# A change to a kernel

A Trainium2 kernel in raw Bass. Each change is traced through the code before it is run; then its result is given, and at the end why.

## The inputs

From the reference program:

~~~python
kernel_name = 'mk_early_fusion_d1_tok_img1024_r4_a06761'
~~~

The reference program's inputs, by name, type and shape:

~~~text
x: float32 [16, 3, 96, 96]
txt: float32 [16, 77, 256]
L0_tok_ln1_g: float32 [768]
L0_tok_ln1_b: float32 [768]
L0_tok_W_proj: float32 [768, 256]
L0_tok_b_proj: float32 [256]
L0_tok_ln2_g: float32 [256]
L0_tok_ln2_b: float32 [256]
L0_tok_cls_token: float32 [1, 1, 256]
L0_tok_pos_emb: float32 [1, 37, 256]
L0_attn_w_attn: float32 [768, 256]
L0_attn_w_proj: float32 [256, 256]
L0_ffn_gate_w: float32 [256, 8]
L0_ffn_w1: float32 [8, 256, 1024]
L0_ffn_b1: float32 [8, 1024]
L0_ffn_w2: float32 [8, 1024, 256]
L0_ffn_b2: float32 [8, 256]
~~~

## The kernel

This version passes the check below. Parts that the changes do not touch are left out, as marked.

~~~python
from contextlib import ExitStack
import concourse.bass as bass
from concourse import mybir
ALU = mybir.AluOpType
ACT = mybir.ActivationFunctionType
AX = mybir.AxisListType
F32 = mybir.dt.float32
BF16 = mybir.dt.bfloat16
F32R = mybir.dt.float32r
I32 = mybir.dt.int32
U32 = mybir.dt.uint32
LN_EPS = 1e-5
MASKED = -1e30
def loop_by(unroll, eng, count, step):
    rest = count % unroll
    for n in range(unroll + rest):
        step(n, n % unroll)
    with eng.Fori(1, count // unroll) as i:
        for n in range(rest, rest + unroll):
            step(unroll * i + n, n % unroll)
def fusion_program(nc, x, txt, ln1_g, ln1_b, w_patch, b_patch, ln2_g, ln2_b, cls_token, pos_emb,
                   w_attn, w_proj, gate_w, w1, b1, w2, b2, out):
    B, C, HH, _ = x.shape
    S, E = txt.shape[1:]
    PS = 16
    G = HH // PS
    T = 1 + G * G + S
    R = B * G
    PD = C * PS * PS
    PC = PD // 128
    EC = E // 128
    H, DK = 16, E // 16
    X, _, F = w1.shape
    FC = F // 128
# ... lines 35 to 38 left out
    RES = E
    NOBODY = 1 << 20
    RING = 4
    PIECES = 3
# ... lines 43 to 50 stand in the diff
            return ctx.enter_context(nc.sbuf_tensor(name, shape, dt))
        def sem(name):
            return ctx.enter_context(nc.semaphore(name))
        experts = sb("experts", [128, X, FC * E])
        w2_sb = experts[:, :, :].rearrange("p e (c d) -> p e c d", c=FC)
# ... lines 56 to 58 left out
        rows = rows_room[0:T, 0:B * E].rearrange("p (b n) -> p b n", b=B)
        w2_last = rows_room[:, 0:FC * E].rearrange("p (c d) -> p c d", c=FC)
        def carver(room):
            taken = [0]
            def carve(width):
                taken[0] += width
# ... lines 65 to 90 stand in the diff
        v_pad = carve(2 * H * 2 * DK).rearrange("p (s g u d) -> p s g u d", s=2, g=H // 2, u=4)[0:T]
        q_sb = carve(EC * T).rearrange("p (c t) -> p c t", c=EC)
        k_pair = carve(2 * EC * T).rearrange("p (c v t) -> p c v t", c=EC, v=2)
        rsum = carve(EC * T)
        oT = carve(EC * T).rearrange("p (k t) -> p k t", k=EC)
        x2 = carve(4 * E).rearrange("p (s n) -> p s n", s=2)[0:T]
        x2T = carve(EC * T).rearrange("p (k t) -> p k t", k=EC)
        carve = carver(work[:, :])
        in_slot = carve(B * SLOT // 2).bitcast(BF16).rearrange("p (b s) -> p b s", b=B)[0:T]
        tagged = carve(B * (2 + PIECES) * NBLK // 2).bitcast(BF16)\
            .rearrange("p (b f k) -> p b f k", b=B, f=2 + PIECES)[0:T]
        carve = carver(work[:, :])
        actT = carve(2 * F).rearrange("p (s c t) -> p s c t", s=2, c=FC)
        blk_out = carve(2 * E).rearrange("p (s n) -> p s n", s=2)
        blkT = carve(2 * E).rearrange("p (s c t) -> p s c t", s=2, c=EC)
        blk_in = carve(RING * 2 * E).rearrange("p (s n) -> p s n", s=RING)
# ... lines 107 to 111 left out
        w_attnT = attn_w[:, 0:EC * 3 * E].rearrange("p (k n) -> p k n", k=EC)
        w_projT = attn_w[:, EC * 3 * E:].rearrange("p (k n) -> p k n", k=EC)
# ... lines 114 to 116 left out
        ident = sb("ident", [128, 128])
        ident_bf = sb("ident_bf", [T, T], BF16)
        mask_bf = sb("mask_bf", [T, HG, T], BF16)
        before = sb("before", [T, T], BF16)
        ones_bf = sb("ones_bf", [T, T], BF16)
        head_of = sb("head_of", [128, H // EC])
        in_pair = sb("in_pair", [128, 2])
# ... lines 124 to 130 stand in the diff
        prs = sb("prs", [R, G, 2])
        zmv = sb("zmv", [R, G, 2])
        zrs = sb("zrs", [R, G, 2])
        six1 = sb("six1", [T, B, 6])
        six2 = sb("six2", [T, 2, 6])
        mv1 = sb("mv1", [T, B, 2])
        rs1 = sb("rs1", [T, B, 2])
        mv2 = sb("mv2", [T, 2, 2])
        rs2 = sb("rs2", [T, 2, 2])
# ... lines 140 to 172 left out
        blk_ex = sb("blk_ex", [1, NBLK], I32)
        ones_f = sb("ones_f", [T, X])
        unused = sb("unused", [1, 1])
# ... lines 176 to 190 stand in the diff
        st_out = [sem("st_out0"), sem("st_out1")]
        pool_const = sem("pool_const")
        pool_chain = sem("pool_chain")
        cls_done = sem("cls_done")
        v_zero = sem("v_zero")
# ... lines 196 to 198 left out
        px_rstd = sem("px_rstd")
        px_norm = sem("px_norm")
        px_T = sem("px_T")
        px_Tcopied = sem("px_Tcopied")
# ... lines 203 to 209 stand in the diff
        pz_pool = sem("pz_pool")
        p_chain = sem("p_chain")
        pz_chain = sem("pz_chain")
        posb_done = sem("posb_done")
        wT_ps = sem("wT_ps")
        wT_copied = sem("wT_copied")
        ln1_chain = sem("ln1_chain")
        ln1_stats = sem("ln1_stats")
        ln1_pool = sem("ln1_pool")
        xn_scaled = sem("xn_scaled")
        xn_ready = sem("xn_ready")
# ... lines 221 to 241 left out
        ln2_pool = sem("ln2_pool")
        ln2_rstd = sem("ln2_rstd")
        x2n_ready = sem("x2n_ready")
# ... lines 245 to 273 left out
        y_biased = sem("y_biased")
        blk_done = sem("blk_done")
        LN1_EARLY, PEELED = 2, 4
# ... lines 277 to 283 stand in the diff
            with eng.Fori(2, B // 2 - 1) as i:
                step(2 * i, 0)
                step(2 * i + 1, 1)
            for s in range(B - 2, B + 2):
                step(s, s % 2)
        def tag(eng, first, last):
# ... lines 290 to 301 stand in the diff
            return isinstance(index, int) and index < least
        block = ctx.enter_context(nc.Block())
        @block.sync
        def _(sp):
            xv = x.rearrange("b c (h p) w -> c b h (p w)", p=PS)
# ... lines 307 to 317 stand in the diff
            sp.dma_start(cls_pos[:, 1, :], pos_emb[0, 0:1, :]).then_inc(ld_cls, 16)
            sp.dma_start(gate_sb[:, :, :], gate_w.rearrange("(k p) x -> p k x", p=128)).then_inc(ld_const, 16)
            sp.dma_start(b1_nat[:, :], b1.rearrange("x (c p) -> (x c) p", p=128)).then_inc(ld_const, 16)
# ... lines 321 to 336 stand in the diff
                sp.wait_ge(x2n_ready, b + 1)
                sp.dma_start(token_rows[bass.ds(b * T, T), :], x2[:, par, :]).then_inc(st_x2[par], 16)
            loop_by(2, sp, B - 1, keep)
            keep(B - 1, (B - 1) % 2)
            sp.wait_ge(proj_ps, B)
            sp.dma_start(b2_bc, b2.partition_broadcast(128)).then_inc(ld_b2, 16)
            sp.wait_ge(pv_ps, B)
            sp.wait_ge(blk_ex_done, 1)
            for k in range(NBLK):
                e = sp.value_load(blk_ex[0:1, k:k + 1], min_val=0, max_val=X - 1)
                if k >= RING:
                    sp.wait_ge(hid_ps, 2 * (k - RING + 1))
                sp.dma_start(w1_now[:, k % RING], w1[bass.ds(e, 1)].rearrange("e (k p) f -> p (e k) f", p=128))\
                    .then_inc(ld_w1[k % RING], 16)
        @block.gpsimd
        def _(pool):
            pool.memset(ident[:, :], 0.0).then_inc(pool_chain, 1)
            pool.memset(ident_bf[:, :], 0.0).then_inc(pool_chain, 1)
            pool.memset(mask_bf[:, :, :], 0.0).then_inc(pool_chain, 1)
            pool.memset(before[:, :], 1.0).then_inc(pool_chain, 1)
# ... lines 357 to 363 stand in the diff
            pool.wait_ge(pool_chain, 5)
            pool.affine_select(out=ident[:, :], in_=ident[:, :], compare_op=ALU.not_equal, fill=1.0,
                               base=0, pattern=[[-1, 128]], channel_multiplier=1).then_inc(pool_const, 1)
            pool.affine_select(out=ident_bf[:, :], in_=ident_bf[:, :], compare_op=ALU.not_equal, fill=1.0,
                               base=0, pattern=[[-1, T]], channel_multiplier=1).then_inc(pool_const, 1)
            pool.affine_select(out=mask_bf[:, :, :], in_=mask_bf[:, :, :], compare_op=ALU.is_ge, fill=MASKED,
                               base=0, pattern=[[0, HG], [-1, T]], channel_multiplier=1).then_inc(pool_const, 1)
            pool.affine_select(out=before[:, :], in_=before[:, :], compare_op=ALU.is_gt, fill=0.0,
                               base=0, pattern=[[1, T]], channel_multiplier=-1).then_inc(pool_const, 1)
            pool.affine_select(out=head_of[:, :], in_=head_of[:, :], compare_op=ALU.is_ge, fill=0.0,
                               base=0, pattern=[[-DK, H // EC]], channel_multiplier=1).then_inc(pool_chain, 1)
            pool.wait_ge(pool_chain, 6)
            pool.affine_select(out=head_of[:, :], in_=head_of[:, :], compare_op=ALU.is_ge, fill=0.0,
                               base=DK - 1, pattern=[[DK, H // EC]], channel_multiplier=-1).then_inc(pool_const, 1)
            pool.iota(expert_no[:, :], pattern=[[1, X]], base=0, channel_multiplier=0,
                      allow_small_or_imprecise_dtypes=True).then_inc(pool_const, 1)
            pool.iota(filled[:, :], pattern=[[SLOT, NFULL]], base=0, channel_multiplier=0,
                      allow_small_or_imprecise_dtypes=True).then_inc(pool_const, 1)
            pool.iota(blk_no[:, :], pattern=[[1, NBLK]], base=0, channel_multiplier=0,
                      allow_small_or_imprecise_dtypes=True).then_inc(pool_const, 1)
            pool.iota(slot_no[:, :], pattern=[[1, SLOT]], base=0, channel_multiplier=0,
                      allow_small_or_imprecise_dtypes=True).then_inc(pool_const, 1)
            pool.iota(tags[:, :, 0], pattern=[[1, B]], base=1, channel_multiplier=0,
                      allow_small_or_imprecise_dtypes=True).then_inc(pool_const, 1)
            pool.iota(tags[:, :, 1], pattern=[[0, B]], base=0, channel_multiplier=1,
                      allow_small_or_imprecise_dtypes=True).then_inc(pool_const, 1)
            def rstd(mv, rs, chain, base):
# ... lines 391 to 440 stand in the diff
                if ahead is not None:
                    pool.wait_ge(xnT_ps, s + 1)
                    normalise(ahead, par)
                if isinstance(s, int) and s + LN1_EARLY < len(LN1_GROUPS):
# ... lines 445 to 451 stand in the diff
                if k >= RING:
                    pool.wait_ge(blk_done, k - RING + 1)
                pool.indirect_dma_start(
# ... lines 455 to 473 left out
                    load_block(k + RING)
                store_block(k)
            for par in range(2):
# ... lines 477 to 513 stand in the diff
            A, V, OX = bank[0], bank[1], bank[7]
            def copy_xnT(n, par):
                act.wait_ge(xnT_ps, n + 1)
                if not early(n, 2):
                    act.wait_ge(v_ps, n - 1)
                act.activation(xnT[:, par, :, :], OX[:, 0:EC * T].rearrange("p (k t) -> p k t", k=EC),
                               ACT.Copy).then_inc(xnT_copied, 1)
            def copy_q(n):
                act.wait_ge(qk_ps, n + 1)
                if not early(n, 1):
                    act.wait_ge(scores_ps, NG * n)
                act.activation(q_sb, A[:, 0:EC * T].rearrange("p (c t) -> p c t", c=EC), ACT.Copy)\
                   .then_inc(q_copied, 1)
            def copy_k(n, v):
                act.activation(k_pair[:, :, v, :], A[:, EC * T:2 * EC * T].rearrange("p (c t) -> p c t", c=EC),
                               ACT.Identity, scale=in_pair[:, v:v + 1]).then_inc(k_copied, 1)
            def copy_v(n, par):
                act.wait_ge(v_ps, n + 1)
                if not early(n, 2):
                    act.wait_ge(pv_ps, n - 1)
                act.activation(v_pad[:, par, :, 0:4:3, :],
                               V[0:T, 0:E].rearrange("p (g v d) -> p g v d", g=H // 2, v=2), ACT.Copy)\
# ... lines 536 to 542 left out
            def attention(s, par):
                f, n, m, r = entry(s), entry(s + 1), entry(s + 2), entry(s - 2)
                def copy_pT(g):
# ... lines 546 to 548 left out
                    act.activation(probsT[:, g, :, :, :],
                                   bank[2 + g][0:T, 0:HG * T].rearrange("p (c v t) -> p c v t", c=EC, v=2),
                                   ACT.Copy).then_inc(pT_copied, 1)
# ... lines 552 to 555 left out
                if r is not None:
# ... lines 557 to 559 left out
                    act.activation(x2T[:, :, :], A[:, 0:EC * T].rearrange("p (k t) -> p k t", k=EC),
                                   ACT.Copy).then_inc(x2T_copied, 1)
# ... lines 562 to 584 left out
            for n, part in enumerate((slice(0, B - 1), slice(B - 1, B))):
                act.wait_ge(l_shifted, n + 1)
                act.activation(lexp[:, part, :], lexp[:, part, :], ACT.Exp).then_inc(l_exp, 1)
            act.activation(unused[:, :], ones_f[0:1, 0:1], ACT.Gelu)
            act.wait_ge(blk_ex_done, 1)
            def upper_w2(k, e):
                for c in range(0, FC, FC // 2):
                    part = slice(c, c + FC // 2)
                    act.activation(w2_up[:, part, :], w2_sb[:, bass.ds(e, 1), part, :], ACT.Copy)\
                       .then_inc(w2_upper, 1)
            def expert(k, par, last=False):
                e = act.value_load(blk_ex[0:1, bass.ds(k, 1)], min_val=0, max_val=X - 1)
                if early(k, 1):
                    upper_w2(k, e)
                for c in range(FC):
                    if c % 4 == 0:
                        act.wait_ge(hid_ps, 2 * k + c // 4 + 1)
                        if not early(k, 2):
                            act.wait_ge(act_split, k - 1)
                    ins = act.activation(actT[:, par, c, :],
                                         bank[2 * par + c // 4][:, c % 4 * 128:(c % 4 + 1) * 128],
                                         ACT.Gelu, bias=b1T[:, bass.ds(e * FC + c, 1)])
                    if c % 4 == 3:
                        ins.then_inc(gelu_done, 1)
                if not early(k, 1) and not last:
# ... lines 610 to 613 left out
            loop_by(2, act, NBLK - 1, expert)
            expert(NBLK - 1, 1, last=True)
# ... lines 616 to 661 stand in the diff
                for k in range(EC):
                    ins = pe.transpose(OX[:, k * T:(k + 1) * T], xn[:, par, k * 128:(k + 1) * 128],
                                       ident[0:T, 0:T])
                ins.then_inc(xnT_ps, 1)
            def project_qk(n, par):
                pe.wait_ge(xnT_copied, n + 1)
                for m in range(2 * EC):
                    for k in range(EC):
                        ins = pe.matmul(A[:, m * T:(m + 1) * T], w_attnT[:, k, m * 128:(m + 1) * 128],
                                        xnT[:, par, k, :], start=(k == 0), stop=(k == EC - 1))
                ins.then_inc(qk_ps, 1)
            def project_v(n, par):
                for k in range(EC):
                    ins = pe.matmul(V[0:T, 0:E], xnT[:, par, k, :], w_attnT[:, k, 2 * E:3 * E],
                                    start=(k == 0), stop=(k == EC - 1))
                ins.then_inc(v_ps, 1)
            def mask(g):
                pe.matmul(bank[2 + g][0:T, 0:HG * T], ident_bf[:, :],
                          mask_bf[:, :, :].rearrange("p h t -> p (h t)"), start=True, stop=False)
            picks = chosen_bf[:, :, :].rearrange("p b x -> p (b x)")
            def early_ranks():
                pe.wait_ge(chosen_done, 1)
                pe.wait_ge(pT_copied, NG * B)
                pe.matmul(bank[4][0:T, 0:B * X], before[:, :], picks, start=True, stop=False)
                for d in range(1, B):
                    pe.matmul(bank[4][0:T, d * X:B * X], ones_bf[:, :], picks[:, 0:(B - d) * X],
                              start=False, stop=False)
                pe.matmul(bank[5][0:T, 0:B * X], ones_bf[:, :], picks, start=True, stop=False)\
# ... lines 690 to 699 stand in the diff
            def attention(s, par):
                f, n, m, b, r = entry(s), entry(s + 1), entry(s + 2), entry(s - 1), entry(s - 2)
                def probs_T(g):
                    pe.wait_ge(exp_done, NG * f + g + 1)
                    for i in range(HG):
                        ins = pe.transpose(bank[2 + g][0:T, i * T:(i + 1) * T], probs[:, g, i, :], ident[0:T, 0:T])
# ... lines 706 to 709 left out
                if r is not None:
                    if f is not None:
                        pe.wait_ge(k_copied, 2 * f + 2)
                    pe.wait_ge(x2n_ready, r + 1)
                    for k in range(EC):
                        ins = pe.transpose(A[:, k * T:(k + 1) * T], x2[:, par, k * 128:(k + 1) * 128],
                                           ident[0:T, 0:T])
                    ins.then_inc(x2T_ps, 1)
                if f is not None:
                    pe.wait_ge(q_copied, f + 1)
                    pe.wait_ge(k_copied, 2 * f + 2)
                    for c in range(EC):
                        for j in range(PAIRS):
                            rows_j = slice(32 * j, 32 * j + 32)
                            ins = pe.matmul(bank[2 + j][0:T, c * 2 * T:(c + 1) * 2 * T], q_sb[rows_j, c, :],
# ... lines 725 to 798 left out
            pe.matmul(bank[5][0:T, last], ones_bf[:, :], picks[:, last], start=False, stop=True).then_inc(rank_ps, 1)
# ... lines 800 to 807 left out
            tell(bank[2][:, 0:2 * NBLK], 0, 2).then_inc(tokens_ps, 1)
            pe.wait_ge(weights_tagged, 1)
            tell(bank[7][:, 0:PIECES * NBLK], 2, 2 + PIECES).then_inc(weights_ps, 1)
# ... lines 811 to 844 left out
            def down_whole(k, par):
                pe.wait_ge(w2_copied, 1)
                pe.wait_ge(y_biased, k - 1)
                for c in range(FC):
                    if c % 4 == 0:
                        pe.wait_ge(gelu_done, 2 * k + c // 4 + 1)
                    ins = pe.matmul(bank[4 + par][:, 0:E], actT[:, par, c, :], w2_last[:, c, :],
# ... lines 852 to 862 left out
            loop_by(RING, pe, NBLK - 2, turn)
# ... lines 864 to 866 left out
        def _(dve):
            patches = px.rearrange("r c (p w q) -> r c w p q", p=PS, w=G)
            def patch_stats(w):
                for c in range(C):
                    if w == 0:
                        dve.wait_ge(ld_x[c], 16)
                    ins = dve.bn_stats(px_six[:, w, c, :], patches[:, c, w])
                ins.then_inc(p_chain, 1)
                dve.wait_ge(p_chain, w + 1)
                dve.bn_aggr(pmv[:, w, :], px_six[:, w, :, :]).then_inc(px_stats, 1)
            def patch_norm(w):
                dve.wait_ge(px_rstd, w + 1)
# ... lines 879 to 921 stand in the diff
                dve.wait_ge(ln1_chain, n + 1)
# ... lines 923 to 934 stand in the diff
                    ins.then_inc(r_chain, 1)
                steps[0] += len(results)
                dve.wait_ge(r_chain, steps[0])
            def shift_logits(first, last):
                n = last - first
                over_x = lmax[:, first:last].unsqueeze(2).to_broadcast([T, n, X])
                lg, key = logits[:, first:last, :], lkey[:, first:last, :]
                then(dve.tensor_reduce(lmax[:, first:last], lg, AX.X, ALU.max))
                dve.tensor_tensor(lexp[:, first:last, :], lg, over_x, ALU.subtract).then_inc(l_shifted, 1)
                then(dve.tensor_tensor(key, lg, over_x, ALU.is_equal))
            def choose(first, last):
                n = last - first
                key, pick = lkey[:, first:last, :], chosen[:, first:last, :]
                then(dve.scalar_tensor_tensor(out=key, in0=key, scalar=float(-X),
                                              in1=expert_no[:, :].unsqueeze(1).to_broadcast([T, n, X]),
                                              op0=ALU.mult, op1=ALU.add))
                then(dve.tensor_reduce(lfirst[:, first:last], key, AX.X, ALU.min))
                then(dve.tensor_tensor(pick, key, lfirst[:, first:last].unsqueeze(2).to_broadcast([T, n, X]),
# ... lines 953 to 956 left out
            dve.wait_ge(pool_const, 14)
            A, V, O, OX = bank[0], bank[1], bank[6], bank[7]
            def attention(s, par):
# ... lines 960 to 964 left out
                def largest(g):
                    dve.wait_ge(scores_ps, NG * f + g + 1)
                    dve.tensor_reduce(smax[:, g, :], bank[2 + g][0:T, 0:HG * T].rearrange("p (h t) -> p h t", h=HG),
                                      AX.X, ALU.max).then_inc(max_done, 1)
                def subtract_largest(g):
# ... lines 970 to 972 left out
                    dve.tensor_tensor(probs[:, g, :, :],
                                      bank[2 + g][0:T, 0:HG * T].rearrange("p (h t) -> p h t", h=HG),
                                      smax[:, g, :].unsqueeze(2).to_broadcast([T, HG, T]),
                                      ALU.subtract).then_inc(shifted, 1)
# ... lines 977 to 999 left out
                if isinstance(s, int) and s + LN1_EARLY < len(LN1_GROUPS):
                    ln1_statistics(s + LN1_EARLY)
                if b is not None:
                    res = x2[:, 1 - par, RES:RES + E]
                    dve.wait_ge(proj_ps, b + 1)
                    if not early(b, 2):
                        dve.wait_ge(st_x2[1 - par], 8 * (b - (1 - par)))
                    dve.tensor_tensor(res, V[0:T, E:2 * E], rows[:, b, :], ALU.add).then_inc(resid_done, 1)
                    dve.wait_ge(resid_done, b + 1)
                    dve.bn_stats(six2[:, 1 - par, :], res).then_inc(ln2_chain, 1)
# ... lines 1010 to 1012 left out
                if b is not None:
                    dve.bn_aggr(mv2[:, 1 - par, :], six2[:, 1 - par, :]).then_inc(ln2_stats, 1)
                if ending:
                    choose(0, B - 1)
                if b is not None:
# ... lines 1018 to 1025 stand in the diff
            def rest_of_weight(n):
                return dve.tensor_tensor(weight[:, :], weight[:, :], tags[:, :, 2 + n], ALU.subtract)
            dve.wait_ge(logit_kept, B)
# ... lines 1029 to 1031 left out
            then(dve.tensor_reduce(lsum[:, :], lexp[:, :, :], AX.X, ALU.add))
            dve.wait_ge(rank_ps, 1)
            then(dve.tensor_reduce(count[:, :], bank[5][0:T, 0:B * X].rearrange("p (b x) -> p x b", b=B),
                                   AX.X, ALU.add),
                 dve.reciprocal(weight[:, :], lsum[:, :]))
            then(dve.tensor_tensor(many[:, :, :], count[:, :].unsqueeze(2).to_broadcast([T, X, NFULL]),
                                   filled[:, :].unsqueeze(1).to_broadcast([T, X, NFULL]), ALU.is_gt),
                 weight_piece(0))
            then(dve.tensor_reduce(nblk[:, :], many[:, :, :], AX.X, ALU.add), rest_of_weight(0))
            then(dve.tensor_tensor_scan(blk_end[:, :], ones_f[:, :], nblk[:, :], 0.0, ALU.mult, ALU.add),
                 weight_piece(1))
            then(dve.tensor_tensor(start[:, :], blk_end[:, :], nblk[:, :], ALU.subtract), rest_of_weight(1))
            then(dve.scalar_tensor_tensor(out=slot_of[:, :, :], in0=start[:, :].unsqueeze(1).to_broadcast([T, B, X]),
                                          scalar=float(SLOT),
                                          in1=bank[4][0:T, 0:B * X].rearrange("p (b x) -> p b x", b=B),
                                          op0=ALU.mult, op1=ALU.add),
                 weight_piece(2))
            then(dve.tensor_tensor(slot_of[:, :, :], slot_of[:, :, :], chosen[:, :, :], ALU.mult))
            then(dve.tensor_reduce(pos_f[:, :], slot_of[:, :, :], AX.X, ALU.add))
# ... lines 1051 to 1054 left out
            dve.tensor_tensor(in_blk[:, :, :], slot_f[:, 1, :].unsqueeze(2).to_broadcast([T, B, NBLK]),
                              blk_no[:, :].unsqueeze(1).to_broadcast([T, B, NBLK]), ALU.is_equal)\
# ... lines 1057 to 1077 left out
            dve.tensor_scalar(to_row[:, :], vacant[:, :], float(-T), None, ALU.add).then_inc(to_row_done, 1)
# ... lines 1079 to 1085 left out
            def expert_of(k, known):
                base, off = k
# ... lines 1088 to 1098 left out
            def lower_w2(k, half, e):
                part = slice(half * FC // 2, (half + 1) * FC // 2)
                dve.wait_ge(w2_upper, 2 * k + half + 1)
                dve.tensor_tensor(w2_low[:, part, :], w2_sb[:, bass.ds(e, 1), part, :],
                                  w2_up[:, part, :].bitcast(F32), ALU.subtract).then_inc(w2_split, 1)
            def finish_block(k, slot, e):
# ... lines 1105 to 1109 left out
                dve.tensor_tensor(y, bank[4 + par][:, 0:E], b2_bc[:, e, :], ALU.add).then_inc(y_biased, 1)
# ... lines 1111 to 1173 left out
~~~

## The check

Each version is built for the chip and then run in the instruction-level simulator with its race detector on. The run must end, and the outputs must be finite and agree with the reference within bounds. A version can fail by a data race, a semaphore race, a deadlock, NaN or inf, wrong values, a read of memory that it has not written, or a refusal by the build. The simulator fills memory that was never written with NaN and refuses most reads of bytes that still belong to an earlier tile. The race detector takes semaphore waits and drains, with what follows from them, as order. Queue order serves between TensorE's matmuls and transposes, except in the row-tile case below; on another engine it does not order a compute instruction's write after an earlier compute instruction's read, whatever the distance. It also counts as data races, when nothing orders them, two engines on one PSUM bank and 32-partition quadrant, reads included; two matmuls from different row tiles of one tiling mode into one bank and quadrant; and two Pool instructions in which different Q7 cores both read or both write the same 16 partitions, the cores being counted from each operand's start partition. A wait on an engine's compute instruction covers its earlier compute instructions. Most reads of SBUF or PSUM bytes last written under another tensor's name are refused, padding included.

## Change 1, to the kernel above

~~~diff
--- before.py
+++ after.py
@@ -43,8 +43,10 @@
     HG = 4
     NG = H // HG
     PAIRS = 4
+    HALF = B // 2
+    TILES = G
+    WP = G // 2
     token_rows = nc.dram_tensor("token_rows", [B * T, 2 * E], F32)
-    patch_rows = nc.dram_tensor("patch_rows", [G, R, E], F32)
     out_rows = out.rearrange("b t d -> (b t) d")
     with ExitStack() as ctx:
         def sb(name, shape, dt=F32):
@@ -65,26 +67,25 @@
                 assert taken[0] <= room.shape[1]
                 return room[:, taken[0] - width:taken[0]]
             return carve
-        carve = carver(experts[:, 3:X, :].rearrange("p e n -> p (e n)"))
+        carve = carver(experts[:, :, :].rearrange("p e n -> p (e n)"))
         px = carve(C * PS * HH).rearrange("p (c n) -> p c n", c=C)[0:R]
         pxn = carve(2 * PD).rearrange("p (s n) -> p s n", s=2)[0:R]
+        pxT = carve(PC * G * R).rearrange("p (c u a v r) -> p c u a v r", c=PC, u=WP, a=2, v=2)
         w_patch_sb = carve(PC * E).rearrange("p (c e) -> p c e", c=PC)
         w_nat = carve(4 * EC * E).rearrange("p (n e) -> p n e", n=4 * EC)
         b1_nat = carve(128)[0:X * FC]
+        pz = carve(TILES * E).rearrange("p (s n) -> p s n", s=TILES)[0:R]
+        b_patch_bc = carve(E)[0:R]
+        ln2_g_bc = carve(E)[0:R]
+        ln2_b_bc = carve(E)[0:R]
+        pos_bc = carve(WP * E).rearrange("p (w n) -> p w n", w=WP)[0:R]
         carve = carver(w1_ring[:, :, :].rearrange("p s n -> p (s n)"))
         probs = carve(H * T).rearrange("p (j i t) -> p j i t", j=PAIRS, i=HG)[0:T]
         probsT = carve(H * T).rearrange("p (j c v t) -> p j c v t", j=PAIRS, c=EC, v=2)[0:T]
+        cls_pos = carve(2 * E).rearrange("p (s n) -> p s n", s=2)[0:1]
+        ln_rows = carve(PD // 2)[0:4]
         WORK = 5120
         work = sb("work", [128, WORK])
-        carve = carver(work[:, :])
-        pxT = carve(2 * PC * R).rearrange("p (s c r) -> p s c r", s=2, c=PC)
-        pz = carve(2 * E).rearrange("p (s n) -> p s n", s=2)[0:R]
-        b_patch_sb = carve(E)[0:1]
-        ones_row = carve(R)[0:1]
-        ln2_g_bc = carve(E)[0:R]
-        ln2_b_bc = carve(E)[0:R]
-        pos_bc = carve(G * E).rearrange("p (w n) -> p w n", w=G)[0:R]
-        cls_pos = carve(2 * E).rearrange("p (s n) -> p s n", s=2)[0:1]
         carve = carver(work[:, :])
         xn = carve(2 * E).rearrange("p (s n) -> p s n", s=2)[0:T]
         xnT = carve(2 * EC * T).rearrange("p (s k t) -> p s k t", s=2, k=EC)
@@ -124,7 +125,7 @@
         ones_pair = sb("ones_pair", [T, 2, 2 * DK])
         minus_half = sb("minus_half", [128, B])
         eps = sb("eps", [128, B])
-        pg = sb("pg", [128, 2, C, PC // C])
+        pg = sb("pg", [128, C, 2, PC // C])
         px_six = sb("px_six", [R, G, C, 6])
         pz_six = sb("pz_six", [R, G, 6])
         pmv = sb("pmv", [R, G, 2])
@@ -176,15 +177,17 @@
         bank = [ctx.enter_context(nc.psum_tensor(f"bank{i}", [128, 512], F32)) for i in range(8)]
         ld_x = [sem(f"ld_x{c}") for c in range(C)]
         ld_patch = sem("ld_patch")
+        ld_ln = sem("ld_ln")
+        pg_ps = sem("pg_ps")
+        pg_ready = sem("pg_ready")
         ld_z = sem("ld_z")
         ld_const = sem("ld_const")
         ld_nat = sem("ld_nat")
         ld_cls = sem("ld_cls")
         ld_txt = sem("ld_txt")
-        ld_tok = sem("ld_tok")
+        ld_rows = [sem("ld_rows0"), sem("ld_rows1")]
         ld_w2 = [sem(f"ld_w2_{e}") for e in range(X)]
         ld_w1 = [sem(f"ld_w1_{s}") for s in range(RING)]
-        st_patch = [sem("st_patch0"), sem("st_patch1")]
         st_x2 = [sem("st_x2_0"), sem("st_x2_1")]
         ld_blk = [sem(f"ld_blk{s}") for s in range(RING)]
         ld_b2 = sem("ld_b2")
@@ -203,7 +206,7 @@
         pz_ps = sem("pz_ps")
         pz_stats = sem("pz_stats")
         pz_rstd = sem("pz_rstd")
-        pz_normed = sem("pz_normed")
+        pz_biased = sem("pz_biased")
         pz_scaled = sem("pz_scaled")
         pz_done = sem("pz_done")
         px_pool = sem("px_pool")
@@ -277,7 +280,9 @@
         later = -(-(B - 2 * LN1_EARLY) // PEELED)
         LN1_GROUPS = [range(2 * n, 2 * n + 2) for n in range(LN1_EARLY)] + \
             [range(n, min(n + later, B)) for n in range(2 * LN1_EARLY, B, later)]
-        PATCH_LOADS = 16 * (3 * (PC // C) + 1)
+        PATCH_LOADS = 16 * (PC // C)
+        Z_LOADS = 16 * 5
+        ROW_LOADS = 16 * 2 * WP
         def attention_steps(eng, step):
             for s in range(PEELED):
                 step(s, s % 2)
@@ -290,12 +295,6 @@
             shape = [T, B, last - first, NBLK]
             return eng.tensor_tensor(tagged[:, :, first:last, :], in_blk[:, :, :].unsqueeze(2).to_broadcast(shape),
                                      tags[:, :, first:last].unsqueeze(3).to_broadcast(shape), ALU.mult)
-        def proj_scale(eng, w):
-            z = pz[:, w % 2, :]
-            eng.wait_ge(pz_normed, w + 1)
-            eng.tensor_tensor(z, z, ln2_g_bc, ALU.mult).then_inc(pz_scaled, 1)
-            eng.wait_ge(pz_scaled, w + 1)
-            eng.tensor_tensor(z, z, pos_bc[:, w, :], ALU.add).then_inc(pz_done, 1)
         def entry(n):
             return n if not isinstance(n, int) or 0 <= n < B else None
         def early(index, least):
@@ -307,11 +306,13 @@
             for c in range(C):
                 sp.dma_start(px[:, c, :], xv[c]).then_inc(ld_x[c], 16)
             sp.wait_ge(ld_patch, PATCH_LOADS)
-            for dst, vec in ((ln2_g_bc, ln2_g), (ln2_b_bc, ln2_b)):
+            for dst, vec in ((b_patch_bc, b_patch), (ln2_g_bc, ln2_g), (ln2_b_bc, ln2_b)):
                 sp.dma_start(dst, vec.partition_broadcast(R)).then_inc(ld_z, 16)
-            pos_v = pos_emb[0, 1:1 + G * G, :].rearrange("(a h w) e -> a h (w e)", a=1, w=G)
-            sp.dma_start(pos_bc.rearrange("r w e -> r (w e)"), pos_v.to_broadcast([B, G, G * E]))\
-               .then_inc(ld_z, 16)
+            pos_v = pos_emb[0:1, 1:1 + G * G, :].rearrange("a (h u v) e -> v a h u e", u=WP, v=2)
+            half = HALF * G
+            for v in range(2):
+                sp.dma_start(pos_bc[v * half:(v + 1) * half, :, :], pos_v[v].to_broadcast([HALF, G, WP, E]))\
+                  .then_inc(ld_z, 16)
             sp.dma_start(w_nat[:, 0:3 * EC, :], w_attn.rearrange("(m p) e -> p m e", p=128)).then_inc(ld_nat, 16)
             sp.dma_start(w_nat[:, 3 * EC:, :], w_proj.rearrange("(m p) e -> p m e", p=128)).then_inc(ld_nat, 16)
             sp.dma_start(cls_pos[:, 0, :], cls_token[0]).then_inc(ld_cls, 16)
@@ -321,16 +322,17 @@
             sp.dma_start(rows[T - S:T, :, :], txt.rearrange("b s e -> s b e")).then_inc(ld_txt, 16)
             sp.wait_ge(cls_done, 1)
             sp.dma_start(rows[0:1, :, :], cls_pos[:, 0:1, :].to_broadcast([1, B, E])).then_inc(ld_txt, 16)
-            for w in range(G + 1):
-                if w < G:
-                    sp.wait_ge(pz_done, w + 1)
-                    sp.dma_start(patch_rows[w], pz[:, w % 2, :]).then_inc(st_patch[w % 2], 16)
-                if w >= 1:
-                    v = w - 1
-                    sp.wait_ge(st_patch[v % 2], 16 * (v // 2 + 1))
-                    sp.dma_start(rows[1 + v:2 + v + G * (G - 1):G, :, :],
-                                 patch_rows[v].rearrange("(b h) e -> h b e", b=B)).then_inc(ld_tok, 16)
-            sp.wait_ge(wT_copied, 4 * EC + 1)
+            for t in range(TILES):
+                a, u = t // WP, t % WP
+                sp.wait_ge(pz_done, t + 1)
+                for v in range(2):
+                    w = 1 + 2 * u + v
+                    sp.dma_start(rows[w:w + G * (G - 1) + 1:G, a * HALF:(a + 1) * HALF, :],
+                                 pz[v * half:(v + 1) * half, t, :].rearrange("(b h) e -> h b e", h=G))\
+                      .then_inc(ld_rows[a], 16)
+            for a in range(2):
+                sp.wait_ge(ld_rows[a], ROW_LOADS)
+            sp.wait_ge(wT_copied, 5)
             for e in range(X):
                 sp.dma_start(w2_sb[:, e], w2[e].rearrange("(c p) d -> p c d", p=128)).then_inc(ld_w2[e], 16)
             def keep(b, par):
@@ -357,7 +359,8 @@
             pool.memset(ones_bf[:, :], 1.0).then_inc(pool_const, 1)
             pool.memset(chosen_bf[:, :, :], 0.0)
             pool.memset(ones_f[:, :], 1.0)
-            pool.memset(ones_row, 1.0).then_inc(pool_const, 1)
+            pool.memset(v_pad[:, :, :, :, :], 0.0).then_inc(v_zero, 1)
+            pool.memset(ones_pair[:, :, :], 0.0).then_inc(v_zero, 1)
             pool.memset(minus_half[:, :], -0.5)
             pool.memset(eps[:, :], LN_EPS).then_inc(pool_const, 1)
             pool.memset(head_of[:, :], 1.0).then_inc(pool_chain, 1)
@@ -391,50 +394,43 @@
                 n, m, _ = mv.shape
                 pool.tensor_tensor(rs[:, :, 1], mv[:, :, 1], eps[0:n, 0:m], ALU.add).then_inc(chain, 1)
                 pool.wait_ge(chain, base + 1)
-                pool.tensor_tensor(rs[:, :, 0], rs[:, :, 1], minus_half[0:n, 0:m], ALU.pow).then_inc(chain, 1)
-                pool.wait_ge(chain, base + 2)
-                return pool.tensor_tensor(rs[:, :, 1], mv[:, :, 0], rs[:, :, 0], ALU.mult)
+                return pool.tensor_tensor(rs[:, :, 0], rs[:, :, 1], minus_half[0:n, 0:m], ALU.pow)
             def patch_rstd(w):
                 pool.wait_ge(px_stats, w + 1)
-                rstd(pmv[:, w:w + 1, :], prs[:, w:w + 1, :], px_pool, 2 * w).then_inc(px_rstd, 1)
-            patch_rstd(0)
-            patch_rstd(1)
-            for w in range(G + 2):
-                if w >= 2:
-                    pool.wait_ge(pz_stats, w - 1)
-                    rstd(zmv[:, w - 2:w - 1, :], zrs[:, w - 2:w - 1, :], pz_pool, 2 * (w - 2)).then_inc(pz_rstd, 1)
-                if w + 2 < G:
-                    patch_rstd(w + 2)
-                if w == 1:
-                    pool.wait_ge(ld_z, 16 * 3)
-                    for v in range(G):
-                        ins = pool.tensor_tensor(pos_bc[:, v, :], pos_bc[:, v, :], ln2_b_bc, ALU.add)
-                    ins.then_inc(posb_done, 1)
-                    pool.wait_ge(posb_done, 1)
-                if 2 <= w < G + 1:
-                    proj_scale(pool, w - 2)
-            for par in range(2):
-                pool.wait_ge(st_patch[par], 8 * G)
-            pool.wait_ge(ld_txt, 32)
-            pool.memset(v_pad[:, :, :, :, :], 0.0).then_inc(v_zero, 1)
-            pool.memset(ones_pair[:, :, :], 0.0).then_inc(v_zero, 1)
+                rstd(pmv[:, w:w + 1, :], prs[:, w:w + 1, :], px_pool, w).then_inc(px_rstd, 1)
+            def tile_rstd(t):
+                pool.wait_ge(pz_stats, t + 1)
+                rstd(zmv[:, t:t + 1, :], zrs[:, t:t + 1, :], pz_pool, t).then_inc(pz_rstd, 1)
+            def add_ln2_b(u):
+                pool.tensor_tensor(pos_bc[:, u, :], pos_bc[:, u, :], ln2_b_bc, ALU.add).then_inc(posb_done, 1)
+            for w in range(G - 1):
+                patch_rstd(w)
             pool.wait_ge(v_zero, 2)
             for v in range(2):
                 ins = pool.memset(ones_pair[:, v, v * DK:(v + 1) * DK], 1.0)
             ins.then_inc(v_ones, 1)
+            pool.wait_ge(ld_z, Z_LOADS)
+            add_ln2_b(0)
+            tile_rstd(0)
+            patch_rstd(G - 1)
+            add_ln2_b(1)
+            add_ln2_b(2)
+            for t in range(1, TILES - 2):
+                tile_rstd(t)
             def ln1_rstd(n):
                 g = slice(LN1_GROUPS[n].start, LN1_GROUPS[n].stop)
                 pool.wait_ge(ln1_stats, n + 1)
-                rstd(mv1[:, g, :], rs1[:, g, :], ln1_pool, 3 * n).then_inc(ln1_pool, 1)
-                pool.wait_ge(ln1_pool, 3 * n + 3)
+                rstd(mv1[:, g, :], rs1[:, g, :], ln1_pool, 2 * n).then_inc(ln1_pool, 1)
+                pool.wait_ge(ln1_pool, 2 * n + 2)
             def normalise(n, par):
                 pool.tensor_tensor(xn[:, par, :], rows[:, n, :],
-                                   rs1[:, n, 0:1].to_broadcast([T, E]), ALU.mult).then_inc(xn_scaled, 1)
+                                   mv1[:, n, 0:1].to_broadcast([T, E]), ALU.subtract).then_inc(xn_scaled, 1)
                 pool.wait_ge(xn_scaled, n - 1)
                 pool.tensor_tensor(xn[:, par, :], xn[:, par, :],
-                                   rs1[:, n, 1:2].to_broadcast([T, E]), ALU.subtract).then_inc(xn_ready, 1)
+                                   rs1[:, n, 0:1].to_broadcast([T, E]), ALU.mult).then_inc(xn_ready, 1)
             for n in range(LN1_EARLY):
                 ln1_rstd(n)
+                tile_rstd(TILES - 2 + n)
             pool.wait_ge(xn_ready, LN1_EARLY)
             def attention(s, par):
                 ahead, b = entry(s + 2), entry(s - 1)
@@ -445,7 +441,7 @@
                     ln1_rstd(s + LN1_EARLY)
                 if b is not None:
                     pool.wait_ge(ln2_stats, b + 1)
-                    rstd(mv2[:, 1 - par:2 - par, :], rs2[:, 1 - par:2 - par, :], ln2_pool, 2 * b).then_inc(ln2_rstd, 1)
+                    rstd(mv2[:, 1 - par:2 - par, :], rs2[:, 1 - par:2 - par, :], ln2_pool, b).then_inc(ln2_rstd, 1)
             attention_steps(pool, attention)
             last_row = pool.to_reg(B * T - 1)
             def load_block(k):
@@ -477,37 +473,33 @@
                 pool.wait_ge(st_out[par], 16 * (NBLK // 2))
         @block.scalar
         def _(act):
-            with nc.allow_non_contiguous_dma(reason="two short vectors, once"):
-                for n, vec in enumerate((ln1_g, ln1_b)):
-                    for u in range(PC // C):
-                        act.dma_start(pg[:, n, :, u],
-                                      vec.rearrange("(u k c) -> u k c", u=PC // C, c=C)[u])\
-                            .then_inc(ld_patch, 16)
+            for n, vec in enumerate((ln1_g, ln1_b)):
+                act.dma_start(ln_rows[2 * n:2 * n + 2, :], vec.rearrange("(u n) -> u n", u=PC // C)).then_inc(ld_ln, 16)
             for u in range(PC // C):
                 act.dma_start(w_patch_sb.rearrange("k (c u) e -> k u c e", c=C)[:, u],
                               w_patch.rearrange("(u k c) e -> u k c e", u=PC // C, c=C)[u]).then_inc(ld_patch, 16)
-            act.dma_start(b_patch_sb, b_patch.partition_broadcast(1)).then_inc(ld_patch, 16)
             act.wait_ge(pool_const, 3)
             act.activation(unused[:, :], eps[0:1, 0:1], ACT.Identity)
-            act.wait_ge(ld_patch, PATCH_LOADS)
-            def patch_evict(w, par):
+            act.wait_ge(pg_ready, 1)
+            def patch_evict(w):
+                par = w % 2
                 act.wait_ge(px_T, w + 1)
-                if not early(w, 2):
-                    act.wait_ge(pz_ps, w - 1)
                 for c in range(PC):
                     src = bank[2 * par + c // 3][:, (c % 3) * R:(c % 3 + 1) * R]
-                    ins = act.activation(pxT[:, par, c, :], src, ACT.Identity,
-                                         bias=pg[:, 1, c // 2, c % 2:c % 2 + 1],
-                                         scale=pg[:, 0, c // 2, c % 2:c % 2 + 1])
+                    ins = act.activation(pxT[:, c, w // 2, :, w % 2, :], src.rearrange("p (a r) -> p a r", a=2),
+                                         ACT.Identity, bias=pg[:, c // 2, 1, c % 2:c % 2 + 1],
+                                         scale=pg[:, c // 2, 0, c % 2:c % 2 + 1])
                 ins.then_inc(px_Tcopied, 1)
-            loop_by(2, act, G, patch_evict)
-            for n in range(3 * EC + EC):
-                act.wait_ge(wT_ps, n + 1)
-                dst = w_attnT[:, :, n * 128:(n + 1) * 128] if n < 3 * EC else \
-                    w_projT[:, :, (n - 3 * EC) * 128:(n - 3 * EC + 1) * 128]
-                act.activation(dst, bank[6][:, 0:EC * 128].rearrange("p (k n) -> p k n", k=EC),
-                               ACT.Copy).then_inc(wT_copied, 1)
-            act.wait_ge(wT_ps, 4 * EC + 1)
+            for w in range(G):
+                patch_evict(w)
+            def keep_wT(g):
+                act.wait_ge(wT_ps, g + 1)
+                dst = w_attnT[:, :, g * 256:(g + 1) * 256] if g < 3 else w_projT[:, :, :]
+                act.activation(dst, bank[6 + g % 2][:, :].rearrange("p (k n) -> p k n", k=EC), ACT.Copy)\
+                   .then_inc(wT_copied, 1)
+            for g in range(4):
+                keep_wT(g)
+            act.wait_ge(wT_ps, 5)
             act.activation(b1T[:, :], bank[6][:, 0:X * FC], ACT.Copy).then_inc(wT_copied, 1)
             act.wait_ge(v_ones, 1)
             act.wait_ge(pairs_known, 1)
@@ -616,46 +608,62 @@
         @block.tensor
         def _(pe):
             pe.wait_ge(pool_const, 7)
-            def patch_T(w, par):
+            def patch_T(w):
+                par = w % 2
                 pe.wait_ge(px_norm, w + 1)
-                if not early(w, 2):
+                if w >= 2:
                     pe.wait_ge(px_Tcopied, w - 1)
                 for c in range(PC):
                     ins = pe.transpose(bank[2 * par + c // 3][:, (c % 3) * R:(c % 3 + 1) * R],
                                        pxn[:, par, c * 128:(c + 1) * 128], ident[0:R, 0:R])
                 ins.then_inc(px_T, 1)
-            def patch_mm(w, par):
-                pe.wait_ge(px_Tcopied, w + 1)
-                if not early(w, 2):
-                    pe.wait_ge(pz_normed, w - 1)
-                pe.matmul(bank[4 + par][0:R, 0:E], ones_row, b_patch_sb, start=True, stop=False)
+            def patch_mm(t):
+                a, u = t // WP, t % WP
+                pe.wait_ge(px_Tcopied, 2 * u + 2)
+                if t >= 2:
+                    pe.wait_ge(pz_biased, t - 1)
                 for c in range(PC):
-                    ins = pe.matmul(bank[4 + par][0:R, 0:E], pxT[:, par, c, :], w_patch_sb[:, c, :],
-                                    start=False, stop=(c == PC - 1))
+                    ins = pe.matmul(bank[4 + t % 2][0:R, 0:E],
+                                    pxT[:, c, u, a, :, :].rearrange("p v r -> p (v r)"), w_patch_sb[:, c, :],
+                                    start=(c == 0), stop=(c == PC - 1))
                 ins.then_inc(pz_ps, 1)
-            patch_T(0, 0)
+            def weight_T(g):
+                if g == 0:
+                    pe.wait_ge(ld_nat, 32)
+                if g >= 2:
+                    pe.wait_ge(wT_copied, g - 1)
+                for k in range(EC):
+                    for i in range(2):
+                        ins = pe.transpose(bank[6 + g % 2][:, k * 256 + i * 128:k * 256 + (i + 1) * 128],
+                                           w_nat[:, 2 * g + i, k * 128:(k + 1) * 128], ident[:, :])
+                ins.then_inc(wT_ps, 1)
+            pe.wait_ge(ld_ln, 32)
+            for c in range(C):
+                ins = pe.transpose(bank[7][:, 4 * c:4 * c + 4], ln_rows.rearrange("r (k c) -> r c k", c=C)[:, c, :],
+                                   ident[0:4, 0:4])
+            ins.then_inc(pg_ps, 1)
+            patch_T(0)
+            patch_T(1)
+            patch_T(2)
             pe.wait_ge(ld_patch, PATCH_LOADS)
-            patch_T(1, 1)
-            patch_mm(0, 0)
-            with pe.Fori(1, G // 2) as i:
-                patch_T(2 * i, 0)
-                patch_mm(2 * i - 1, 1)
-                patch_T(2 * i + 1, 1)
-                patch_mm(2 * i, 0)
-            patch_mm(G - 1, 1)
-            for n in range(4 * EC):
-                if n == 0:
-                    pe.wait_ge(ld_nat, 32)
-                if n >= 1:
-                    pe.wait_ge(wT_copied, n)
-                for k in range(EC):
-                    ins = pe.transpose(bank[6][:, k * 128:(k + 1) * 128],
-                                       w_nat[:, n, k * 128:(k + 1) * 128], ident[:, :])
-                ins.then_inc(wT_ps, 1)
-            pe.wait_ge(wT_copied, 4 * EC)
+            patch_mm(0)
+            patch_T(3)
+            patch_T(4)
+            patch_mm(1)
+            patch_T(5)
+            patch_mm(2)
+            pe.wait_ge(pg_ready, 1)
+            weight_T(0)
+            patch_mm(3)
+            weight_T(1)
+            patch_mm(4)
+            weight_T(2)
+            weight_T(3)
+            pe.wait_ge(wT_copied, 3)
             pe.wait_ge(ld_const, 32)
             pe.transpose(bank[6][:, 0:X * FC], b1_nat[:, :], ident[0:X * FC, 0:X * FC]).then_inc(wT_ps, 1)
-            pe.wait_ge(wT_copied, 4 * EC + 1)
+            patch_mm(5)
+            pe.wait_ge(wT_copied, 5)
             A, V, O, OX = bank[0], bank[1], bank[6], bank[7]
             def norm_T(n, par):
                 pe.wait_ge(xn_ready, n + 1)
@@ -690,10 +698,10 @@
                   .then_inc(early_ranks_ps, 1)
             norm_T(0, 0)
             pe.wait_ge(px_Tcopied, G)
-            pe.wait_ge(pz_normed, G)
             project_qk(0, 0)
             project_v(0, 0)
             norm_T(1, 1)
+            pe.wait_ge(pz_biased, TILES)
             for g in range(NG):
                 mask(g)
             pe.wait_ge(v_ones, 1)
@@ -879,43 +887,52 @@
                 if w >= 2:
                     dve.wait_ge(px_T, w - 1)
                 dve.tensor_scalar(pxn[:, w % 2, :].rearrange("r (c p q) -> r c p q", c=C, p=PS),
-                                  patches[:, :, w], prs[:, w, 0:1], prs[:, w, 1:2],
-                                  ALU.mult, ALU.subtract).then_inc(px_norm, 1)
-            def proj_stats(w):
-                dve.wait_ge(pz_ps, w + 1)
-                dve.bn_stats(pz_six[:, w, :], bank[4 + w % 2][0:R, 0:E]).then_inc(pz_chain, 1)
-                dve.wait_ge(pz_chain, w + 1)
-                dve.bn_aggr(zmv[:, w, :], pz_six[:, w, :]).then_inc(pz_stats, 1)
-            def proj_norm(w):
-                dve.wait_ge(pz_rstd, w + 1)
-                if w >= 2:
-                    dve.wait_ge(st_patch[w % 2], 16 * (w // 2))
-                dve.tensor_scalar(pz[:, w % 2, :], bank[4 + w % 2][0:R, 0:E], zrs[:, w, 0:1], zrs[:, w, 1:2],
-                                  ALU.mult, ALU.subtract).then_inc(pz_normed, 1)
+                                  patches[:, :, w], pmv[:, w, 0:1], prs[:, w, 0:1],
+                                  ALU.subtract, ALU.mult).then_inc(px_norm, 1)
+            def tile_stats(t):
+                z = pz[:, t, :]
+                dve.wait_ge(pz_ps, t + 1)
+                dve.tensor_tensor(z, bank[4 + t % 2][0:R, 0:E], b_patch_bc, ALU.add).then_inc(pz_biased, 1)
+                dve.wait_ge(pz_biased, t + 1)
+                dve.bn_stats(pz_six[:, t, :], z).then_inc(pz_chain, 1)
+                dve.wait_ge(pz_chain, t + 1)
+                dve.bn_aggr(zmv[:, t, :], pz_six[:, t, :]).then_inc(pz_stats, 1)
+                dve.wait_ge(pz_stats, t + 1)
+                dve.scalar_tensor_tensor(out=z, in0=z, scalar=zmv[:, t, 0:1], in1=ln2_g_bc,
+                                         op0=ALU.subtract, op1=ALU.mult).then_inc(pz_scaled, 1)
+            def tile_rows(t):
+                z = pz[:, t, :]
+                if t < WP:
+                    dve.wait_ge(posb_done, t + 1)
+                dve.wait_ge(pz_scaled, t + 1)
+                dve.wait_ge(pz_rstd, t + 1)
+                dve.scalar_tensor_tensor(out=z, in0=z, scalar=zrs[:, t, 0:1], in1=pos_bc[:, t % WP, :],
+                                         op0=ALU.mult, op1=ALU.add).then_inc(pz_done, 1)
             dve.wait_ge(pool_const, 8)
             dve.tensor_reduce(in_pair[:, :], head_of[:, :].rearrange("p (j v) -> p v j", v=2), AX.X, ALU.add)\
                .then_inc(pairs_known, 1)
+            dve.wait_ge(pg_ps, 1)
+            dve.tensor_copy(pg[:, :, :, :].rearrange("p c n u -> p (c n u)"), bank[7][:, 0:4 * C]).then_inc(pg_ready, 1)
             patch_stats(0)
             patch_stats(1)
-            for w in range(G + 2):
-                if w < G:
-                    patch_norm(w)
-                if w >= 2:
-                    proj_stats(w - 2)
-                if w + 2 < G:
-                    patch_stats(w + 2)
-                if w >= 2:
-                    proj_norm(w - 2)
-                if w == 2:
-                    dve.wait_ge(ld_cls, 32)
-                    dve.tensor_tensor(cls_pos[:, 0, :], cls_pos[:, 0, :], cls_pos[:, 1, :], ALU.add)\
-                       .then_inc(cls_done, 1)
-            dve.wait_ge(posb_done, 1)
-            proj_scale(dve, G - 1)
-            dve.wait_ge(ld_txt, 32)
-            dve.wait_ge(ld_tok, 16 * G)
+            for w in range(G - 2):
+                patch_norm(w)
+                patch_stats(w + 2)
+            dve.wait_ge(ld_z, Z_LOADS)
+            tile_stats(0)
+            patch_norm(G - 2)
+            tile_rows(0)
+            patch_norm(G - 1)
+            dve.wait_ge(ld_cls, 32)
+            dve.tensor_tensor(cls_pos[:, 0, :], cls_pos[:, 0, :], cls_pos[:, 1, :], ALU.add)\
+               .then_inc(cls_done, 1)
+            for t in range(1, TILES - 2):
+                tile_stats(t)
+                tile_rows(t)
             def ln1_statistics(n):
                 entries = LN1_GROUPS[n]
+                if entries.start <= HALF < entries.stop:
+                    dve.wait_ge(ld_rows[1], ROW_LOADS)
                 for b in entries:
                     ins = dve.bn_stats(six1[:, b, :], rows[:, b, :])
                 ins.then_inc(ln1_chain, 1)
@@ -923,12 +940,18 @@
                 for b in entries:
                     ins = dve.bn_aggr(mv1[:, b, :], six1[:, b, :])
                 ins.then_inc(ln1_stats, 1)
-            for n in range(LN1_EARLY):
-                ln1_statistics(n)
-            dve.wait_ge(ln1_pool, 3)
+            dve.wait_ge(ld_txt, 32)
+            dve.wait_ge(ld_rows[0], ROW_LOADS)
+            ln1_statistics(0)
+            tile_stats(TILES - 2)
+            dve.wait_ge(ln1_pool, 2)
             for b in LN1_GROUPS[0]:
-                dve.tensor_scalar(xn[:, b, :], rows[:, b, :], rs1[:, b, 0:1], rs1[:, b, 1:2],
-                                  ALU.mult, ALU.subtract).then_inc(xn_ready, 1)
+                dve.tensor_scalar(xn[:, b, :], rows[:, b, :], mv1[:, b, 0:1], rs1[:, b, 0:1],
+                                  ALU.subtract, ALU.mult).then_inc(xn_ready, 1)
+            tile_rows(TILES - 2)
+            ln1_statistics(1)
+            tile_stats(TILES - 1)
+            tile_rows(TILES - 1)
             steps = [0]
             def then(*results):
                 for ins in results:
@@ -1018,8 +1041,8 @@
                     dve.wait_ge(ln2_rstd, b + 1)
                     if not early(b, 2):
                         dve.wait_ge(x2T_ps, b - 1)
-                    dve.tensor_scalar(x2[:, 1 - par, 0:E], x2[:, 1 - par, RES:RES + E], rs2[:, 1 - par, 0:1],
-                                      rs2[:, 1 - par, 1:2], ALU.mult, ALU.subtract).then_inc(x2n_ready, 1)
+                    dve.tensor_scalar(x2[:, 1 - par, 0:E], x2[:, 1 - par, RES:RES + E], mv2[:, 1 - par, 0:1],
+                                      rs2[:, 1 - par, 0:1], ALU.subtract, ALU.mult).then_inc(x2n_ready, 1)
             attention_steps(dve, attention)
             def weight_piece(n):
                 return dve.tensor_copy(tags[:, :, 2 + n], weight[:, :])
~~~

### Trace

1. Hunks in order.
- Constants: HALF, TILES=G and WP=G//2 are added; `patch_rows` (DRAM) goes.
- Carving: `pxT`, `pz` and the broadcast vectors move from `work` to `experts`; `cls_pos` and new `ln_rows` go to `w1_ring`; `ones_row` goes.
- `pg` is reordered. New semaphores are ld_ln, pg_ps, pg_ready, ld_rows[2] and pz_biased; ld_tok, st_patch and pz_normed go. Load totals change.
- `proj_scale` goes.
- sync: new broadcasts, direct SBUF row copies, `wait_ge(wT_copied, 5)`.
- gpsimd memsets: the `ones_row` memset goes, the `v_pad` and `ones_pair` memsets move up.
- gpsimd: `rstd` has two steps; new tile order; subtract-then-multiply normalise.
- scalar: `ln_rows` loads, evict into `pxT`, grouped `keep_wT`.
- tensor: new patch and weight order on banks 0-7.
- vector: `tile_stats`, `tile_rows`, new LN1 start, LN2 operands.

2. Sizes. `patch_mm(5)` as the last tile gives G=6, WP=3. With C=3: PD=768, PC=6, and EC=2, E=256 from the 256-column groups. Is there room in `experts`? For B=16, R=96: px 4608, pxn 1536, pxT 3456, w_patch 1536, w_nat 2048, b1_nat 128, pz 1536, three vectors 768, pos_bc 768. The sum is 16384 floats. FC=8 (two groups of four) gives X*2048, which is 16384 for X=8. It fits exactly under these inferred values, and the `carve` assert accepts equality.

3. LN1 parameters. `ln_rows` row 2n+u holds vec[u*384 .. +384]. The transpose for c picks elements 3k+c and writes bank 7 columns 4c+2n+u. `pg` flattened as (c n u) has the same index, and the evict reads `pg[:, c // 2, 1, c % 2]` as bias and index 0 as scale. The layout is right. `ld_ln` reaches 32 from two DMAs. Bank 7 is read by VectorE before `pg_ready`, which PE awaits before `weight_T(0)`.

4. Patch pipeline, circular? PE runs T0, T1, T2, mm0, T3, T4, mm1, T5, mm2. VectorE does norm 0-3, then `tile_stats(0)` waits pz_ps 1. mm0 needs px_Tcopied 2, which ACT gives after T1. T3 needs norm 3, already done. norm 4 needs px_T 3; `tile_rows(0)` needs posb_done 1 and pz_rstd 1, which Pool issues before `patch_rstd(5)`. norm 5 needs px_T 4 from T3. T4 and T5 follow. mm3, mm4 and mm5 need pz_biased 2, 3 and 4, from `tile_stats(1..3)`. No cycle here. Banks 4/5 alternate: mm2 rewrites bank 4 after pz_biased 1, the only PSUM read of tile 0.

5. Weight transposes. Groups 0..3 use banks 6, 7, 6, 7, waiting wT_copied 1 for g=2 and 2 for g=3. The b1 transpose reuses bank 6 after 3. ACT makes four copies plus b1T, so 5 is reached, matching sync and PE. `norm_T(0,0)` writes bank 7 after 5.

6. Rows and w2. Tiles 0-2 feed ld_rows[0]: three tiles, two DMAs, 96 = ROW_LOADS. VectorE has finished tiles 0-3 when it waits for it. Groups for B=16 are {0,1},{2,3},{4-6},{7-9},{10-12},{13-15}; start 7 <= 8 < 10 makes n=3 wait for ld_rows[1]. Can w2 overwrite staging? Sync waits both ld_rows, so all pz_done, which covers VectorE's earlier reads of px and, through pz_ps, PE's pxT reads; wT_copied 5 covers w_nat and b1_nat.

7. The source `pz[v * half:(v + 1) * half, t, :].rearrange("(b h) e -> h b e", h=G)` puts b, a step of six whole partitions, in a non-leading SBUF dimension. The Trainium skill's DMA rules say such a pattern builds and runs but mis-addresses on the chip. The old code took this view on DRAM. Whether the simulator follows that is not stated. This remains a possible wrong-value fault, met only if the run ends.

8. The `rstd` counters. It now gives one chain increment per call. px_pool base w, pz_pool base t and ln2_pool base b agree. LN1 adds the final increment to the same semaphore: two per group, base 2n, waits 2n+1 and 2n+2; VectorE waits 2. The formula (x−mean)*rstd matches the old result. In the tile path, (z−mean)*g, then *rstd + (pos+ln2_b), is also the right algebra.

9. Which waits belong to the removed `pool.memset(ones_row, 1.0).then_inc(pool_const, 1)`? Readers are scalar `wait_ge(pool_const, 3)`, tensor 7, vector 8 and vector `dve.wait_ge(pool_const, 14)`. Old increments in order: ones_bf 1, ones_row 2, eps 3, ident 4, ident_bf 5, mask_bf 6, before 7, head_of (second select) 8, expert_no 9, filled 10, blk_no 11, slot_no 12, tags column 0 13, tags column 1 14. Each old threshold names its producer exactly.

10. The new count: ones_bf 1, eps 2, ident 3, ident_bf 4, mask_bf 5, before 6, head_of 7, expert_no 8, filled 9, blk_no 10, slot_no 11, tags column 0 12, tags column 1 13. The two memsets moved into this place increment v_zero, not pool_const. Waits 3, 7 and 8 are met one instruction later than before and still cover eps, before and head_of. Wait 14 is not met: the total is 13.

11. Could another increment supply the fourteenth? The Pool text from the first memset to `def rstd` is complete between printed code and diff, and the diff adds no pool_const increment. The old printed total is exactly 14. Left-out Pool lines 455 to 473 lie in the block-loading part after `attention_steps(pool, attention)`, so even an increment there would come too late: Pool's attention waits for `ln2_stats`, which VectorE gives only inside its own attention, behind the wait for 14.

12. What stops: VectorE finishes tile 5, then stands at 14 before its attention. It never gives max_done, ln2_stats or x2n_ready. Pool, sync's `keep(0)`, PE and ACT stall behind it. Nothing clears this on any schedule.

13. Early neighbours. v_pad lies in `work`, where this version stages nothing beforehand, so its early memset has no prior reader. `ones_pair` ones follow `wait_ge(v_zero, 2)`. In-place `tile_stats` and `tile_rows` wait pz_biased, pz_stats and pz_scaled. No race appears before the stall.

14. Weighing: the count of 13 against a wait for 14 is certain on every schedule. The partition-stepping DMA source ranks below it, as a wrong-value or refusal risk. The forecast is a hang at `dve.wait_ge(pool_const, 14)`.

Verdict before the run: it deadlocks (chance of passing: 3 in 100).

### Result

The version was refused by the build.

~~~text
AssertionError: Cannot rearrange SBTensorHandle or PSumTensorHandle across different partitions
  line 1194, in kernel: fusion_program(nc, *args)
  line 303, in fusion_program: @block.sync
  line 331, in _: pz[v * half:(v + 1) * half, t, :].rearrange("(b h) e -> h b e", h=G))\
~~~

## Trying a fix

Step 7 found the refused line: "(b h) e -> h b e" splits partitions of `pz`, an SBUF tensor. A repair needs partition-leading copies, hence HALF per `v` and a `ROW_LOADS` to match. Step 10 found the hidden fault: `pool_const` stops at 13; `minus_half` can supply the second increment, restoring every threshold.

~~~diff
--- before.py
+++ after.py
@@ -283,5 +283,5 @@
         PATCH_LOADS = 16 * (PC // C)
         Z_LOADS = 16 * 5
-        ROW_LOADS = 16 * 2 * WP
+        ROW_LOADS = 16 * 2 * WP * HALF
         def attention_steps(eng, step):
             for s in range(PEELED):
@@ -328,7 +328,8 @@
                 for v in range(2):
                     w = 1 + 2 * u + v
-                    sp.dma_start(rows[w:w + G * (G - 1) + 1:G, a * HALF:(a + 1) * HALF, :],
-                                 pz[v * half:(v + 1) * half, t, :].rearrange("(b h) e -> h b e", h=G))\
-                      .then_inc(ld_rows[a], 16)
+                    for b in range(HALF):
+                        first = v * half + b * G
+                        sp.dma_start(rows[w:w + G * (G - 1) + 1:G, a * HALF + b, :], pz[first:first + G, t, :])\
+                          .then_inc(ld_rows[a], 16)
             for a in range(2):
                 sp.wait_ge(ld_rows[a], ROW_LOADS)
@@ -362,5 +363,5 @@
             pool.memset(v_pad[:, :, :, :, :], 0.0).then_inc(v_zero, 1)
             pool.memset(ones_pair[:, :, :], 0.0).then_inc(v_zero, 1)
-            pool.memset(minus_half[:, :], -0.5)
+            pool.memset(minus_half[:, :], -0.5).then_inc(pool_const, 1)
             pool.memset(eps[:, :], LN_EPS).then_inc(pool_const, 1)
             pool.memset(head_of[:, :], 1.0).then_inc(pool_chain, 1)
~~~

Each copy now moves G partitions of one batch entry, with partitions leading on both sides, and the total counts WP tiles, two values of `v` and HALF copies. `pool_const` again reaches 14, with `eps` third. The new risk is the larger semaphore total, 768 for the inferred sixteen batch entries. Instructions built after the refused line have not been tested, so another refusal or race may remain, but the printed order shows none. Chance of passing: 72 in 100.

The patched version passed the check.

The run confirms that the two mends together pass the check; neither was tested alone, and the patched version was not run on a chip. It cures both faults and keeps the direct SBUF copies, giving up the single DMA per tile and `v`. "hence HALF per `v`" is too strong: G copies, one per `h`, or a route through DRAM also keep partitions whole. The wait for 14 could instead become 13.

## Why change 1 failed

The deciding rule comes from the message: in raw Bass, a view of an `SBTensorHandle` or `PSumTensorHandle` may not be rearranged across partitions. No semaphore or schedule plays a part in the refusal. Before the change the same split was applied to `patch_rows` in DRAM, where no dimension is a partition.

The hidden second fault has its own rule: a wait for a count above all the increments never ends. The removed `ones_row` memset had supplied one of the fourteen, the second in order.

On a chip. The build refuses this version, so no program exists and nothing reaches a chip.

The trace in hindsight. Step 7 found the right line and the right step of six partitions, but left it as "a possible wrong-value fault, met only if the run ends". Step 14 then ranked it below the hang, although it mentioned a refusal, and a refusal comes before any run. The printed code gave a warning: its SBUF rearranges, such as `ln_rows.rearrange("r (k c) -> r c k", c=C)`, keep dim 0 whole, and before the change the `(b h)` split had been on DRAM.

The count in steps 9 to 12 is right on recount: 14 `pool_const` increments before, 13 after. Only step 10's "one instruction later" is loose: waits 3, 7 and 8 are met one `pool_const` increment later, and for 3 and 7 another Pool instruction, on `head_of`, lies between. That is a second fault of the refused version, and its hang was not run. The patched version does not have it, since the `minus_half` memset brings the count back to 14. Step 2's sum of 16384 and step 6's groups also hold for the inferred shapes.

To carry over. When a copy that went through DRAM is redirected to read SBUF directly, or any other view of SBUF or PSUM is rearranged, check whether the rearrange splits or moves the partition dimension. In raw Bass, rank a view that does so as a build refusal, ahead of any hang or wrong value.
